# A change to a kernel

A Trainium2 kernel in raw Bass. Each change is traced through the code before it is run; then its result is given, and at the end why.

## The inputs

The reference program's inputs, by name, type and shape:

~~~text
L0_attn_x: float32 [2, 2048, 256]
L0_attn_f_in_w: float32 [1160, 256]
L0_attn_f_conv_w: float32 [640, 4]
L0_attn_f_conv_b: float32 [640]
L0_attn_f_dt_bias: float32 [8]
L0_attn_f_A_log: float32 [8]
L0_attn_f_Dp: float32 [8]
L0_attn_f_norm_w: float32 [512]
L0_attn_f_out_w: float32 [256, 512]
L0_attn_b_in_w: float32 [1160, 256]
L0_attn_b_conv_w: float32 [640, 4]
L0_attn_b_conv_b: float32 [640]
L0_attn_b_dt_bias: float32 [8]
L0_attn_b_A_log: float32 [8]
L0_attn_b_Dp: float32 [8]
L0_attn_b_norm_w: float32 [512]
L0_attn_b_out_w: float32 [256, 512]
L0_ffn_q_w: float32 [256, 256]
L0_ffn_k_w: float32 [256, 256]
L0_ffn_v_w: float32 [256, 256]
L0_ffn_out_w: float32 [256, 256]
L0_ffn_gate_w: float32 [256, 256]
L0_ffn_gate_b: float32 [256]
L0_ffn_scale_w: float32 [16, 16]
L0_ffn_n1_g: float32 [256]
L0_ffn_n1_b: float32 [256]
L0_ffn_n2_g: float32 [256]
L0_ffn_n2_b: float32 [256]
L0_ffn_moe_gate_w: float32 [256, 8]
L0_ffn_moe_gate_b: float32 [8]
L0_ffn_w1: float32 [8, 256, 512]
L0_ffn_b1: float32 [8, 512]
L0_ffn_ln_g: float32 [8, 512]
L0_ffn_ln_b: float32 [8, 512]
L0_ffn_w2: float32 [8, 512, 256]
L0_ffn_b2: float32 [8, 256]
L0_ffn_res_scale: float32 [8]
~~~

## The kernel

This version passes the check below. Parts that the changes do not touch are left out, as marked.

~~~python
from contextlib import ExitStack
import concourse.bass as bass
from concourse import mybir
from concourse.alu_op_type import AluOpType as ALU
F32 = mybir.dt.float32
BF16 = mybir.dt.bfloat16
U32 = mybir.dt.uint32
ACT = mybir.ActivationFunctionType
AX_X = mybir.AxisListType.X
P = 128
BATCH, SEQ, D = 2, 2048, 256
TOK = BATCH * SEQ
NCH = TOK // P
KD = D // P
BLK = 512
CPB = BLK // P
NBLK = TOK // BLK
BPS = SEQ // BLK
DI, NST, NH, HP = 512, 64, 8, 64
CI = DI // P
CX = (DI + 2 * NST) // P
TAPS = 4
EPS = 1e-5
AH, HD = 16, 16
# ... lines 25 to 28 left out
        self.sem, self.events, self.by, self.raised = sem, list(events), by, 0
        self.value = {e: by * (i + 1) for i, e in enumerate(self.events)}
    def up(self, *event):
        e = event[0] if len(event) == 1 else event
        assert self.events[self.raised] == e, (self.events[self.raised], e)
        self.raised += 1
        return self.sem, self.by
    def at(self, *event):
        return self.sem, self.value[event[0] if len(event) == 1 else event]
# ... lines 38 to 42 left out
    def up(self):
        self.n += 1
        return self.sem, 1
# ... lines 46 to 53 left out
    def events(self, name, events):
        return Signal(self.engine(name), events, 1)
# ... lines 56 to 71 left out
        for what, lag in stages:
# ... lines 73 to 88 left out
def norm_and_steps(nc, sems, ctx, K, io, xnT, sp, cum_dram, w_in, chan, loaded):
# ... lines 90 to 131 left out
    with nc.Block() as block:
# ... lines 133 to 144 left out
        def _(act):
# ... lines 146 to 154 left out
            nc.scalar.activation(tmp[:, :, :], tmp[:, :, :], ACT.Exp).then_inc(*act_steps.up("exp"))
# ... lines 156 to 158 left out
            nc.scalar.activation(neg_a[:, :], a_log[:, :], ACT.Exp).then_inc(*act_steps.up("a"))
            act.wait_ge(*dve_steps.at("rest"))
            nc.scalar.activation(sp["eto"][:, :, :], rest[:, :, :], ACT.Exp).then_inc(*act_steps.up("eto"))
            for r in range(2):
                o = slice(r * NST, (r + 1) * NST)
                nc.scalar.activation(sp["etot"][o, :, :].rearrange("p d (g j) -> p (d g) j", j=NH // 2),
                                     flat(totp).rearrange("p (a j r) -> p a j r", j=NH // 2, r=2)[o, :, :, r], ACT.Exp)
# ... lines 166 to 200 left out
        def _(ve):
# ... lines 202 to 205 left out
            for what, b in order:
# ... lines 207 to 211 left out
                if what == "turn":
# ... lines 213 to 215 left out
                    for i in range(CPB):
                        g = b * CPB + i
                        n = nc.vector.tensor_scalar(xn[:, b % 2, i, :], x[:, g, :], mv[:, g, 0:1], rstd[:, g:g + 1],
                                                    ALU.subtract, ALU.mult)
# ... lines 220 to 224 left out
            nc.vector.tensor_tensor(g3(raw, 0), dtp[:, :, 0, :], bias[0], ALU.add).then_inc(*own.up())
            nc.vector.tensor_tensor(g3(tmp, 1), dtp[:, :, 1, :], bias[1], ALU.add).then_inc(*dve_steps.up("tmp"))
# ... lines 227 to 237 left out
            nc.vector.scalar_tensor_tensor(sp["dt"][:, :, :], raw[:, :, :], 0.0, lg[:, :, :],
                                           ALU.max, ALU.add).then_inc(*own.up())
            ve.wait_ge(*own.last())
            for d in range(2):
                v = nc.vector.tensor_tensor(g3(da, d), g3(sp["dt"], d),
                                            neg_a[:, d * NH:(d + 1) * NH].unsqueeze(1).to_broadcast([P, NCH, NH]),
                                            ALU.mult)
# ... lines 245 to 262 left out
def mamba_order():
    yield from (("project", 0, c) for tiles in TILES_AT for c in tiles)
    yield from [("decays_to", 0, 0), ("decays", 0, 0), ("silu_x", 0, 0), ("silu_z", 0, 0), ("products", 0, 0),
                ("decays_to", 0, 1)]
    for q in range(NQ):
# ... lines 268 to 275 left out
        if more:
            yield "project", n + 1, TILES_AT[j][0]
# ... lines 278 to 286 left out
        if more:
            yield from (("project", n + 1, c) for c in TILES_AT[j][1:])
# ... lines 289 to 305 left out
def mamba(nc, sems, ctx, K, io, to_dram, cum_dram, xnT, sp, w_in, chan, loaded, acc):
# ... lines 307 to 327 left out
    S = sb("state", [P, 2, DI // 2])
# ... lines 329 to 333 left out
    up = ps("state_psum", [P, BLK])
# ... lines 335 to 343 left out
    tiles = of("project")
    users = []
    for what, n, x in order:
        if what == "project":
# ... lines 348 to 350 left out
    bank = {u: rot[i % 3] for i, u in enumerate(users)}
    before = {u: users[i - 3] for i, u in enumerate(users) if i >= 3}
    halves = [slice(r * NST, (r + 1) * NST) for r in range(2)]
# ... lines 354 to 401 left out
    with nc.Block() as block:
        @block.sync
        def _(sp_):
# ... lines 405 to 411 left out
            for q in range(NQ):
# ... lines 413 to 425 left out
                for r in range(0 if starts(q) else 2):
                    rows = cum_dram[g:g + NH, :].rearrange("(j r) t -> r j t", r=2)[r]
                    nc.sync.dma_start(heads(cum2[halves[r], q % 2, :], NH // 2, P),
# ... lines 429 to 431 left out
        def _(pe):
            for what, n, x in order:
                d, sl, ch = BLOCKS[n][0], n % 2, slice(x % CPB * P, (x % CPB + 1) * P)
                q, two = x, x % 2
                if what == "project":
# ... lines 437 to 445 left out
                    for k in range(KD):
                        m = nc.tensor.matmul(bank[user][:, :], w_in[:, k, col:col + P],
# ... lines 448 to 461 left out
                if what == "across":
# ... lines 463 to 470 left out
                    if not starts(q):
                        pe.wait_ge(*c_ready.at(q))
                        pe.wait_ge(*s_ready.at(q - 1))
                        for h in range(NH):
                            o, j = halves[h % 2], h // 2
# ... lines 476 to 481 left out
                    for r in range(2):
                        m = nc.tensor.matmul(up[halves[r], 0:DI // 2], btok[:, two, :],
# ... lines 484 to 486 left out
                if what == "project_out":
                    pe.wait_ge(*squared.at(q))
                    pe.wait_ge(*bank_read(before["rows", q]))
                    nc.tensor.matmul(bank["rows", q][:, D:D + 1], sq[:, two, 0, :], K["over_di"], start=True,
# ... lines 491 to 493 left out
                    for c in range(CI):
                        m = nc.tensor.matmul(bank["rows", q][:, 0:D], yg[:, two, c, :], w_out[d][:, c, :],
# ... lines 496 to 498 left out
        def _(act):
            for what, n, x in order:
                d, sl, q, two = BLOCKS[n][0], n % 2, x, x % 2
                if what == "project" and x < CX:
                    act.wait_ge(*projected.at(n, x))
                    act.wait_ge(*halo.at(n, x))
                    t = bank["tile", n, x]
                    nc.scalar.copy(pre[:, x, TAPS - 1:], t[:, :]).then_inc(*act_own.up())
                    act.wait_ge(*act_own.last())
                    nc.scalar.activation(t[:, :], t[:, :], ACT.Identity, bias=cbias(d, x),
                                         scale=tap(d, x, TAPS - 1)).then_inc(*conv_in.up(n, x))
                if what == "project" and CX <= x < CX + CI - 1:
# ... lines 511 to 513 left out
                    nc.scalar.copy(zs[:, sl, x - CX, :], bank["tile", n, x][:, :]).then_inc(*z_act.up(n, x))
# ... lines 515 to 535 left out
                if what == "decays_to" and not starts(q):
# ... lines 537 to 539 left out
                    nc.scalar.activation(ce[:, two, :], cum2[:, q % 2, :], ACT.Exp).then_inc(*c_spread.up(q))
                if what == "decays":
                    act.wait_ge(*clamped.at(q))
                    nc.scalar.activation(M[:, two, :], M[:, two, :], ACT.Exp).then_inc(*m_exp.up(q))
                if what == "project_out" and d == 0:
                    act.wait_ge(*rows_out.at(q))
                    act.wait_ge(*rooted.at(q))
                    nc.scalar.mul(acc[:, chunk_at(q), :], bank["rows", q][:, 0:D],
                                  rrms[:, two:two + 1]).then_inc(*acc_act.up(q))
        @block.vector
        def _(ve):
# ... lines 551 to 559 left out
            for what, n, x in order:
                d, sl, ch = BLOCKS[n][0], n % 2, slice(x % CPB * P, (x % CPB + 1) * P)
                q, two = x, x % 2
                if what == "project" and x < CX:
                    c = x
                    t = bank["tile", n, c]
                    out = xs[:, sl, c, :] if c < CI else bc[:, :]
                    ve.wait_ge(*conv_in.at(n, c))
                    for i in range(TAPS - 2, 0, -1):
                        nc.vector.scalar_tensor_tensor(t[:, :], pre[:, c, i:i + BLK], tap(d, c, i), t[:, :], ALU.mult,
                                                       ALU.add).then_inc(*own.up())
# ... lines 571 to 576 left out
                    nc.vector.scalar_tensor_tensor(out, pre[:, c, 0:BLK], tap(d, c, 0), t[:, :], ALU.mult,
                                                   ALU.add).then_inc(*conv.up(n, c))
# ... lines 579 to 585 left out
                if what == "project" and x == CX + CI - 1:
                    ve.wait_ge(*projected.at(n, x))
                    nc.vector.tensor_copy(zs[:, sl, x - CX, :], bank["tile", n, x][:, :]).then_inc(*z_dve.up(n, x))
# ... lines 589 to 598 left out
                if what == "products":
# ... lines 600 to 603 left out
                    nc.vector.tensor_tensor(heads(xdt[:, two, :], NH, HP), heads(xt[:, :], NH, HP),
                                            over_last(scan_of("dt", d, q), HP), ALU.mult).then_inc(*x_dt.up(q))
# ... lines 606 to 610 left out
                    nc.vector.tensor_tensor(mm, mm, over_mid(gb[:, 0:P], NH), ALU.mult).then_inc(*m_ready.up(q))
                if what == "across":
# ... lines 613 to 615 left out
                    else:
                        ve.wait_ge(*s_decayed.at(q))
                        v = nc.vector.tensor_tensor(S[:, two, :], up[:, 0:DI // 2], S[:, two, :], ALU.add)
# ... lines 619 to 623 left out
                    nc.vector.tensor_tensor(y, y, xd[:, sl, :, ch], ALU.add).then_inc(*y_skip.up(q))
# ... lines 625 to 630 left out
                    nc.vector.tensor_tensor(yg[:, two, :, :], y[:, :, span(0, P, d)],
                                            zs[:, sl, :, span(q % CPB * P, P, d)], ALU.mult).then_inc(*gated.up(q))
                if what == "project_out":
# ... lines 634 to 636 left out
                    nc.vector.tensor_scalar_add(ms[:, two:two + 1], bank["rows", q][:, D:D + 1],
                                                EPS).then_inc(*mean_read.up(q))
                    if d == 1:
# ... lines 640 to 642 left out
                        nc.vector.scalar_tensor_tensor(acc[:, g, :], bank["rows", q][:, 0:D], rrms[:, two:two + 1],
                                                       acc[:, g, :], ALU.mult, ALU.add).then_inc(*acc_dve.up(q))
        @block.gpsimd
        def _(po):
            for what, n, x in order:
                d, sl, ch = BLOCKS[n][0], n % 2, slice(x % CPB * P, (x % CPB + 1) * P)
                q, two = x, x % 2
                if what == "products":
                    po.wait_ge(*x_dt.at(q))
                    if q >= 2:
                        po.wait_ge(*s_summed.at(q - 2))
                    nc.gpsimd.tensor_tensor(heads(xw[:, two, :], NH, HP), heads(xdt[:, two, :], NH, HP),
                                            over_last(scan_of("eto", d, q), HP), ALU.mult).then_inc(*x_w.up(q))
                    if not starts(q):
                        po.wait_ge(*c_spread.at(q))
                        ceh = heads(ce[:, two, :], NH // 2, P)
                        nc.gpsimd.tensor_tensor(ceh, ceh, over_mid(CT[:, sl, ch], NH // 2),
                                                ALU.mult).then_inc(*c_ready.up(q))
                if what == "across":
                    if not starts(q):
                        po.wait_ge(*s_ready.at(q - 1))
                        po.wait_ge(*y_summed.at(q - 1))
                        nc.gpsimd.tensor_tensor(heads(S[:, two, :], NH // 2, HP), heads(S[:, 1 - two, :], NH // 2, HP),
                                                over_last(scan_of("etot", d, q), HP),
                                                ALU.mult).then_inc(*s_decayed.up(q))
                    po.wait_ge(*gated.at(q))
                    if q >= 2:
                        po.wait_ge(*rows_out.at(q - 2))
                    nc.gpsimd.tensor_tensor(sq[:, two, :, :], yg[:, two, :, :], yg[:, two, :, :],
                                            ALU.mult).then_inc(*pool_own.up())
                    po.wait_ge(*pool_own.last())
                    nc.gpsimd.tensor_tensor(sq[:, two, 0:2, :], sq[:, two, 0:2, :], sq[:, two, 2:4, :],
                                            ALU.add).then_inc(*pool_own.up())
                    po.wait_ge(*pool_own.last())
                    nc.gpsimd.tensor_tensor(sq[:, two, 0, :], sq[:, two, 0, :], sq[:, two, 1, :],
                                            ALU.add).then_inc(*squared.up(q))
                if what == "project_out":
                    po.wait_ge(*mean_read.at(q))
                    if q >= 2:
                        po.wait_ge(*(acc_act if BLOCKS[(q - 2) // CPB][0] == 0 else acc_dve).at(q - 2))
                    nc.gpsimd.tensor_tensor(rrms[:, two:two + 1], ms[:, two:two + 1], K["power"],
                                            ALU.pow).then_inc(*rooted.up(q))
Q_TERMS = (0, 0, 1, 1, 0, 2)
# ... lines 686 to 692 stand in the diff
KT = SEQ // P
# ... lines 694 to 703 stand in the diff
            return scope.enter_context(nc.sbuf_tensor(name, shape, dt))[:]
        self.srcT = srcT
        self.qs = sb("q_stack", [ROWS + MROWS, 2, HG, SEQ], BF16)
        self.ks = sb("k_stack", [ROWS + MROWS, 2, HG, SEQ], BF16)
        self.w_qk = sb("w_qk", [P, KD, NG, 3 * HG * HD])
        self.w_sc = sb("w_sc", [P, NG, HG * HD])
        self.raw = sb("qk_raw", [P, 2, BLK])
        self.ez = sb("q_scale", [P, BLK])
        self.parts = sb("qk_parts", [P, 2, 3, BLK], BF16)
        self.ones = sb("ones_row", [MROWS, P], BF16)
        self.qk_dram = nc.dram_tensor("qk_rows", (2, P, 3, SEQ), BF16, kind="Internal").ap()
        blocks = [(n, s) for n in range(len(GROUPS)) for s in range(SB)]
        halves = [(n, j) for n in range(len(GROUPS)) for j in range(2)]
        self.loaded = sems.dma("w_qk_load", range(2))
        self.one = sems.events("ones_row_ready", [0])
        self.ones_in = sems.dma("ones_fill", [0])
        self.projected = sems.events("qk_projected", blocks)
        self.scaled = sems.events("qk_scale_summed", halves)
# ... lines 722 to 728 stand in the diff
        self.rest = sems.events("qk_rest", blocks)
        self.low = sems.events("qk_low", blocks)
        self.rest2 = sems.events("qk_rest2", blocks)
        self.saved = [sems.dma(f"parts_save{s}", [(n, kind) for n in range(len(GROUPS)) for kind in "qk"])
                      for s in range(SB)]
        self.stacked = [sems.dma(f"stack{slot}", [(n, t, kind) for n in range(slot, len(GROUPS), 2)
                                                         for t in range(TERMS) for kind in "qk"]) for slot in range(2)]
    def blocks(self, j):
        w = HG * HD
        return [(2 * j + i, self.raw[:, i, :], self.parts[:, i, :, :], slice(i * w, (i + 1) * w)) for i in range(2)]
def split_on_tensor(nc, pe, S, n, j, what, i, bank, free):
    w = HG * HD
    b, g = GROUPS[n]
    if what == "project":
        s = 2 * j + i
        cols = slice(b * SEQ + s * BLK, b * SEQ + (s + 1) * BLK)
        if (n, s) == (0, 0):
            pe.wait_ge(*S.loaded.all())
        if free:
            pe.wait_ge(*free)
        for k in range(KD):
            m = nc.tensor.matmul(bank[:, :], S.w_qk[:, k, g, i * w:(i + 2) * w], S.srcT[:, k, cols], start=(k == 0),
                                 stop=(k == KD - 1))
        m.then_inc(*S.projected.up(n, s))
    if what == "scale":
        if free:
            pe.wait_ge(*free)
        for s, x, _, q in S.blocks(j):
            pe.wait_ge(*S.raw_in.at(n, s))
            m = nc.tensor.matmul(bank[q, :], S.w_sc[q, g, :], x[q, :], start=True, stop=True, skip_group_check=True)
        m.then_inc(*S.scaled.up(n, j))
def split_on_scalar(nc, act, S, n, j, what, i, bank):
    if what == "project":
        s = 2 * j + i
        act.wait_ge(*S.projected.at(n, s))
        if (n, j) != (0, 0):
            act.wait_ge(*(S.rest2.at(n, s - 2) if j else S.rest2.at(n - 1, s + 2)))
        nc.scalar.copy(S.raw[:, i, :], bank[:, :]).then_inc(*S.raw_in.up(n, s))
    if what == "scale":
# ... lines 768 to 774 stand in the diff
            if (n, j) != (0, 0):
                act.wait_ge(*(S.saved[s - 2].at(n, "k") if j else S.saved[s + 2].at(n - 1, "k")))
            nc.scalar.copy(p[:, 0, :], x).then_inc(*S.high.up(n, s))
    if what == "low":
# ... lines 779 to 803 stand in the diff
            nc.gpsimd.tensor_tensor(x, x, p[:, 0, :], ALU.subtract).then_inc(*S.rest.up(n, s))
    if what == "low":
        for s, x, p, _ in S.blocks(j):
            po.wait_ge(*S.low.at(n, s))
            nc.gpsimd.tensor_tensor(p[:, 2, :], x, p[:, 1, :], ALU.subtract).then_inc(*S.rest2.up(n, s))
def split_on_sync(nc, sp_, S, n, j):
    w = HG * HD
    for s, _, p, q in S.blocks(j):
        sp_.wait_ge(*S.rest2.at(n, s))
        if n >= 2:
            sp_.wait_ge(*S.stacked[n % 2].at(n - 2, TERMS - 1, "k"))
        k = slice(w - q.start, 2 * w - q.start)
        for kind, row, of in (("q", 0, q), ("k", w, k)):
            nc.sync.dma_start(S.qk_dram[n % 2, row:row + w, :, s * BLK:(s + 1) * BLK],
                              p[of, :, :]).then_inc(*S.saved[s].up(n, kind))
def stack_on_sync(nc, sp_, S, n, t, scored):
    slot = n % 2
    if t == 0:
        for s in range(SB):
            sp_.wait_ge(*S.saved[s].at(n, "k"))
        if n >= 2:
            sp_.wait_ge(*scored)
    for kind, dst, base, part in (("q", S.qs, 0, Q_TERMS[t]), ("k", S.ks, HG * HD, K_TERMS[t])):
        rows = S.qk_dram[slot, base:base + HG * HD, part, :].rearrange("(h r) c -> r h c", h=HG)
        nc.sync.dma_start(dst[t * HD:(t + 1) * HD, slot, :, :], rows).then_inc(*S.stacked[slot].up(n, t, kind))
def residual_and_values(nc, sems, ctx, K, io, mixed, srcT, S, V, src_mv, src_rstd, x1_dram, x1_saved):
    def sb(name, shape, dt=F32):
        return ctx.enter_context(nc.sbuf_tensor(name, shape, dt))
    def ps(name, shape, dt=F32):
        return ctx.enter_context(nc.psum_tensor(name, shape, dt))
    x = sb("x_again", [P, 3, CPB, D])
    src = sb("src", [P, 2, CPB, D])
    stat = sb("r_stat", [P, 2, CPB, 6])
    mv = sb("r_mv", [P, 2, CPB, 2])
    rstd = sb("r_rstd", [P, 2, CPB])
    stat2 = sb("s_stat", [P, 2, CPB, 6])
    w_v = sb("w_v", [P, KD, D])
    tbank = [ps(f"src_t{i}", [P, BLK]) for i in range(3)]
    vbank = [ps(f"v_psum{i}", [P, BLK]) for i in range(3)]
    sbank = [ps(f"split_psum{i}", [P, BLK]) for i in range(2)]
    xv = io["x"].rearrange("b (c p) d -> p (b c) d", p=P)
    flat = S.ks[ROWS:, :, :, :].rearrange("p a h c -> p (a h c)")
# ... lines 846 to 852 stand in the diff
            if 0 <= at < NBLK:
                order.append((what, at, 0, 0))
        for j, start in enumerate((5, 9)):
            order += [(what, 0, j, i) for wait, (what, i) in zip(rounds, SPLIT) if start + wait == b]
        if b == 14:
            order += [("stack", 0, 0, t) for t in range(TERMS)]
    users = [(what, n, j, i) for what, n, j, i in order if what in ("project", "scale")]
    bank = {u: sbank[i % 2] for i, u in enumerate(users)}
    before = {u: users[i - 2] for i, u in enumerate(users) if i >= 2}
    def bank_read(u):
        what, n, j, i = u
        return S.raw_in.at(n, 2 * j + i) if what == "project" else S.ez_in.at(n, j)
    x_load = [sems.dma(f"x_again{i}", range(i, NBLK, 3)) for i in range(3)]
    w_load = sems.dma("w_v_load", [0])
    one = sems.events("v_ones", [0])
    mixed_var = sems.events("mixed_variance", range(NBLK))
    mixed_rstd = sems.events("mixed_rstd", range(NBLK))
    normed = sems.events("mixed_normed", range(NBLK))
    x1 = sems.events("x1_ready", range(NBLK))
    src_var = sems.events("src_variance", range(NBLK))
    src_root = sems.events("src_rstd_ready", range(NBLK))
    src_in = sems.events("src_ready", range(NBLK))
    turned = sems.events("src_turned", turns)
    src_t = sems.events("src_t_stored", turns)
    v_summed = sems.events("v_summed", pairs)
    v_stored = sems.events("v_stored", pairs)
    own = sems.own("stage3_vector")
    with nc.Block() as block:
        @block.sync
        def _(sp_):
            for what, b, j, t in order:
                if what == "load":
                    if b >= 3:
                        sp_.wait_ge(*x1.at(b - 3))
                    nc.sync.dma_start(x[:, b % 3, :, :],
                                      xv[:, b * CPB:(b + 1) * CPB, :]).then_inc(*x_load[b % 3].up(b))
                if what == "residual":
                    c = slice(b * CPB, (b + 1) * CPB)
                    sp_.wait_ge(*x1.at(b))
                    nc.sync.dma_start(x1_dram[:, c, :], mixed[:, c, :]).then_inc(*x1_saved.up(b))
                if what == "save":
                    split_on_sync(nc, sp_, S, b, j)
                if what == "stack":
                    stack_on_sync(nc, sp_, S, b, t, None)
        @block.scalar
        def _(act):
# ... lines 899 to 904 left out
            for what, b, j, i in order:
# ... lines 906 to 910 left out
                if what == "values":
                    if b == 0:
                        act.wait_ge(*one.at(0))
                    for pair in range(b * CPB // 2, (b + 1) * CPB // 2):
                        act.wait_ge(*v_summed.at(pair))
                        for two in range(2):
                            v = nc.scalar.copy(V[:, 2 * pair + two, :, 0:HD],
                                               heads(vbank[pair % 3][:, two * D:(two + 1) * D], AH, HD))
                        v.then_inc(*v_stored.up(pair))
                if what in ("project", "scale"):
                    split_on_scalar(nc, act, S, b, j, what, i, bank[what, b, j, i])
                if what in ("high", "low"):
                    split_on_scalar(nc, act, S, b, j, what, i, None)
        @block.tensor
        def _(pe):
            for what, b, j, i in order:
# ... lines 927 to 936 left out
                if what == "values":
                    pe.wait_ge(*src_t.at(b, KD - 1))
                    if b == 0:
                        pe.wait_ge(*w_load.at(0))
                    for pair in range(b * CPB // 2, (b + 1) * CPB // 2):
                        if pair >= 3:
                            pe.wait_ge(*v_stored.at(pair - 3))
                        for two in range(2):
                            at = slice((2 * pair + two) * P, (2 * pair + two + 1) * P)
                            for k in range(KD):
                                m = nc.tensor.matmul(vbank[pair % 3][:, two * D:(two + 1) * D], srcT[:, k, at],
                                                     w_v[:, k, :], start=(k == 0), stop=(k == KD - 1),
                                                     skip_group_check=True)
                        m.then_inc(*v_summed.up(pair))
                if what in ("project", "scale"):
                    u = what, b, j, i
                    split_on_tensor(nc, pe, S, b, j, what, i, bank[u], bank_read(before[u]) if u in before else None)
        @block.vector
        def _(ve):
            nc.vector.memset(S.ones, 1.0).then_inc(*S.one.up(0))
            for what, b, j, i in order:
                c = slice(b * CPB, (b + 1) * CPB)
                two = b % 2
                if what == "mixed":
                    var_on_vector(nc, ve, own, lambda i: mixed[:, b * CPB + i, :], stat[:, two, :, :],
                                  mv[:, two, :, :], rstd[:, two, :], CPB, mixed_var.up(b))
                if what == "residual":
                    ve.wait_ge(*mixed_rstd.at(b))
                    for i in range(CPB):
                        g = b * CPB + i
                        v = nc.vector.tensor_scalar(mixed[:, g, :], mixed[:, g, :], mv[:, two, i, 0:1],
                                                    rstd[:, two, i:i + 1], ALU.subtract, ALU.mult)
                    v.then_inc(*normed.up(b))
                if what == "source":
                    ve.wait_ge(*x1.at(b))
                    var_on_vector(nc, ve, own, lambda i: mixed[:, b * CPB + i, :], stat2[:, two, :, :],
                                  src_mv[:, c, :], src_rstd[:, c], CPB, src_var.up(b))
                if what == "turn":
                    ve.wait_ge(*src_root.at(b))
                    if b >= 2:
                        ve.wait_ge(*turned.at(b - 2, KD - 1))
                    for i in range(CPB):
                        g = b * CPB + i
# ... lines 980 to 987 stand in the diff
                    nc.vector.tensor_tensor(x1_[q1, :], x1_[q1, :], S.ez[q1, :], ALU.mult).then_inc(*S.upper.up(b, j))
        @block.gpsimd
        def _(po):
            nc.gpsimd.memset(V[:, :, :, HD:HD + 1], 1.0).then_inc(*one.up(0))
            for what, b, j, i in order:
                c = slice(b * CPB, (b + 1) * CPB)
                if what == "mixed":
                    po.wait_ge(*mixed_var.at(b))
                    rsqrt_on_pool(nc, rstd[:, b % 2, :], K["power"], CPB, mixed_rstd.up(b))
                if what == "residual":
                    po.wait_ge(*normed.at(b))
                    po.wait_ge(*x_load[b % 3].at(b))
                    nc.gpsimd.tensor_tensor(mixed[:, c, :], mixed[:, c, :], x[:, b % 3, :, :],
                                            ALU.add).then_inc(*x1.up(b))
                if what == "source":
                    po.wait_ge(*src_var.at(b))
                    rsqrt_on_pool(nc, src_rstd[:, c], K["power"], CPB, src_root.up(b))
                if what in ("scale", "multiply", "high", "low"):
                    split_on_pool(nc, po, S, b, j, what, False)
UNITS = [(n, q) for n in range(len(GROUPS)) for q in range(SB)]
NU = len(UNITS)
LEAD = KT + 4
SPLIT_STEPS = 25
def attention_order():
    due = {}
    def plan(t, what):
        due.setdefault(t, []).append(what)
    total = NU * KT
    done = 3 - LEAD
    for n in range(1, len(GROUPS)):
        first = (n - 1) * SB * KT + 2
        t0 = max(first - 2 * SPLIT_STEPS, done)
        for j in range(2):
            for wait, (what, i) in zip(SPLIT_AT, SPLIT):
                plan(t0 + SPLIT_STEPS * j + wait, (what, n, j, i))
        done = t0 + 2 * SPLIT_STEPS
        for t in range(TERMS):
            plan(max(first, done) + t, ("stack", n, 0, t))
    for u in range(NU):
        plan(u * KT - LEAD + KT - 1, ("negate", u, 0, 0))
        plan(u * KT - LEAD + KT + 1, ("turn_rows", u, 0, 0))
        plan(u * KT + KT + 2, ("turn_out", u, 0, 0))
# ... lines 1030 to 1044 left out
def attention(nc, sems, ctx, K, S, V, attn):
# ... lines 1046 to 1061 left out
    splits = ("project", "scale")
    users = [step for step in order if step[0] in ("max", "turn_rows", "turn_out", *splits)]
    bank = {u: rbank[i % 3] for i, u in enumerate(users)}
    before = {u: users[i - 3] for i, u in enumerate(users) if i >= 3}
# ... lines 1066 to 1071 left out
    negated = sems.events("max_negated", range(NU))
    part_of = sems.events("max_part_ready", [(u, i) for u in range(NU) for i in range(MROWS)])
# ... lines 1074 to 1084 left out
    def bank_read(step):
        what, n, j, i = step
# ... lines 1087 to 1092 left out
        return S.raw_in.at(n, 2 * j + i) if what == "project" else S.ez_in.at(n, j)
    def back(u, k, n):
        return divmod(u * KT + k - n, KT)
    with nc.Block() as block:
        @block.sync
        def _(sp_):
            for what, u, j, i in order:
# ... lines 1100 to 1105 left out
                if what == "save":
# ... lines 1107 to 1110 left out
        def _(pe):
            pe.wait_ge(*zero.at(0))
            for step in order:
# ... lines 1114 to 1127 left out
                if what == "max":
# ... lines 1129 to 1135 left out
                    nc.tensor.matmul(bank[step][:, :], qs[0:ROWS, n % 2, h, at:at + P],
                                     ks[0:ROWS, n % 2, h, i * BLK:(i + 1) * BLK], start=True,
                                     stop=True).then_inc(*summed.up(u, k, i))
                if what == "turn_rows":
                    turned = bank[step][0:HG * MROWS, 0:BLK // 2].bitcast(BF16)
# ... lines 1141 to 1160 left out
                if what == "turn_out":
                    pe.wait_ge(*pv_out.at(u))
                    pe.wait_ge(*bank_read(before[step]))
                    for c in range(CPB):
                        t = nc.tensor.transpose(bank[step][:, c * P:(c + 1) * P], pvs[:, c * P:(c + 1) * P], K["ident"])
                    t.then_inc(*out_turned.up(u))
                if what in splits:
                    split_on_tensor(nc, pe, S, u, k, what, i, bank[step],
                                    bank_read(before[step]) if step in before else None)
        @block.scalar
        def _(act):
            for step in order:
                what, u, k, i = step
                if what == "score":
# ... lines 1175 to 1177 left out
                    nc.scalar.activation(pt[:, (k * 2 + i) % 4, :, :], ebank[i][:, :, :],
                                         ACT.Exp).then_inc(*exped.up(u, k, i))
                if what == "turn_rows":
                    act.wait_ge(*rows_turned.at(u))
                    if u >= 2:
                        act.wait_ge(*max_row[u % 2].at(u - 2, HG - 1))
                    nc.scalar.copy(mrow[:, u % 2, :],
                                   bank[step][0:HG * MROWS, 0:BLK // 2].bitcast(BF16)).then_inc(*rows_stored.up(u))
                if what == "weigh" and k == KT - 1:
                    act.wait_ge(*weighed.at(u, k, 1))
                    if u:
                        act.wait_ge(*out_turned.at(u - 1))
                    nc.scalar.copy(pvs[:, :], pv[:, :]).then_inc(*pv_out.up(u))
                if what in splits:
                    split_on_scalar(nc, act, S, u, k, what, i, bank[step])
                if what in ("high", "low"):
                    split_on_scalar(nc, act, S, u, k, what, i, None)
        @block.vector
        def _(ve):
            nc.vector.memset(pv[:, :], 0.0).then_inc(*zero.up(0))
            for step in order:
                what, u, k, i = step
                if what == "max":
                    h, c = k // CPB, k % CPB
                    ve.wait_ge(*summed.at(u, k, i))
                    if u and k == 0 and i == 0:
                        ve.wait_ge(*negated.at(u - 1))
                    nc.vector.tensor_reduce(mx[:, c * HG + h, i:i + 1], bank[step][:, :], AX_X,
                                            ALU.max).then_inc(*maxed.up(u, k, i))
                if what == "negate":
                    ve.wait_ge(*maxed.at(u, KT - 1, CPB - 1))
                    if u:
                        ve.wait_ge(*part_of.at(u - 1, MROWS - 1))
                    nc.vector.tensor_reduce(neg[:, :], mx[:, :, :], AX_X, ALU.max,
                                            negate=True).then_inc(*negated.up(u))
                if what == "turn_out":
                    n, q = UNITS[u]
                    b, g = GROUPS[n]
                    o = bank[step][:, :].rearrange("p (n w) -> p n w", w=32)
                    ve.wait_ge(*out_turned.at(u))
                    if u:
                        ve.wait_ge(*divided.at(u - 1))
                    nc.vector.reciprocal(rden[:, :].unsqueeze(2), o[:, :, HD:HD + 1]).then_inc(*denominator.up(u))
                    ve.wait_ge(*denominator.at(u))
                    for c in range(CPB):
                        v = nc.vector.tensor_tensor(heads(attn[:, b * KT + q * CPB + c, g * HG * HD:(g + 1) * HG * HD],
# ... lines 1224 to 1231 stand in the diff
                if what == "negate":
                    po.wait_ge(*negated.at(u))
                    if u:
                        po.wait_ge(*rows_turned.at(u - 1))
                    for part in range(MROWS):
                        if part:
                            po.wait_ge(*pool_own.last())
                        nc.gpsimd.tensor_copy(mparts[:, :, part], neg[:, :]).then_inc(*part_of.up(u, part))
                        if part < MROWS - 1:
                            po.wait_ge(*part_of.at(u, part))
                            nc.gpsimd.tensor_tensor(neg[:, :], neg[:, :], mparts[:, :, part],
                                                    ALU.subtract).then_inc(*pool_own.up())
                if what in ("scale", "multiply", "high", "low"):
                    split_on_pool(nc, po, S, u, j, what, True)
TILES = NCH + NE - 1
WROW = KD * FF + FT * D + 2 * FT
BROW = FF + D + 1
GATE_LOADS = ("gate_w", "attn_out_w", "router_w", "gate_b", "n1", "router_b", "iotas")
def gate_and_route(nc, sems, ctx, K, io, attn, gT, x1_dram, x1_saved, src_mv, src_rstd, wsum, pos, tile_w, tile_b,
                   to_dram, loaded, scattered):
    def sb(name, shape, dt=F32):
        return ctx.enter_context(nc.sbuf_tensor(name, shape, dt))
    def ps(name, shape, dt=F32):
        return ctx.enter_context(nc.psum_tensor(name, shape, dt))
    w_gate = sb("w_gate", [P, KD, D])
    w_o = sb("w_o", [P, KD, D])
    w_r = sb("w_router", [P, KD, NE])
    gb = sb("gate_b", [P, KD])
    rowsv = sb("rows_n1", [P, 2, D])
    b_r = sb("router_b", [P, NE])
    iota = sb("iotas", [P, NE + TILES + 1])
    oT = sb("attn_t", [P, 2, KD, BLK])
    sig = sb("gate_sig", [P, 2, BLK])
    x1 = sb("x1_block", [P, 3, CPB, D])
    res = sb("attn_res", [P, 3, CPB, D])
    stat = sb("n1_stat", [P, 2, CPB, 6])
    mv = sb("n1_mv", [P, 2, CPB, 2])
    rstd = sb("n1_rstd", [P, 2, CPB])
    xrT = sb("xr_t", [P, 2, 2, KD * P])
    logit = sb("logits", [P, NCH, NE])
    top = sb("top_v", [P, NCH, NE])
    topi = sb("top_i", [P, NCH, NE], U32)
    topf = sb("top_f", [P, NCH, 2])
# ... lines 1275 to 1286 left out
    order = list(lagged((("load", 0), ("turn", 0), ("source", 1), ("gate", 1), ("project", 2), ("norm", 3),
                         ("route", 5), ("turn_xr", 4)), NBLK))
    halves = [(b, i) for b in range(NBLK) for i in range(2)]
# ... lines 1290 to 1293 left out
    turned = sems.events("heads_turned", halves)
    heads_t = sems.events("heads_t_stored", halves)
    gate_in = sems.events("gate_summed", halves)
    sig_in = sems.events("gate_sigmoid", halves)
    gated = sems.events("gated", halves)
    src_in = sems.events("src_again", range(NBLK))
    attn_in = sems.events("attn_projected", halves)
    summed = sems.events("residual_added", halves)
# ... lines 1302 to 1304 left out
    xr_turned = sems.events("xr_turned", halves)
    xr_t = sems.events("xr_t_stored", halves)
    logit_sum = sems.events("logits_summed", halves)
# ... lines 1308 to 1312 left out
    with nc.Block() as block:
# ... lines 1314 to 1323 left out
        def _(act):
# ... lines 1325 to 1348 left out
            nc.scalar.activation(sm[:, 1, :], sm[:, 1, :], ACT.Exp).then_inc(*act_route.up(0))
        @block.tensor
        def _(pe):
            for what, b in order:
# ... lines 1353 to 1373 left out
                if what == "project":
# ... lines 1375 to 1410 left out
            nc.tensor.matmul(ranks[:, 0, :, :].rearrange("p g e -> p (g e)"), K["before"], hf, start=True, stop=True,
                             skip_group_check=True)
# ... lines 1413 to 1415 left out
        def _(ve):
            for what, b in order:
                two, three = b % 2, b % 3
                if what == "source":
                    ve.wait_ge(*x1_load[three].at(b))
                    for i in range(CPB):
                        g = b * CPB + i
                        v = nc.vector.tensor_scalar(x1[:, three, i, :], x1[:, three, i, :], src_mv[:, g, 0:1],
                                                    src_rstd[:, g:g + 1], ALU.subtract, ALU.mult)
                    v.then_inc(*src_in.up(b))
                if what == "project":
                    ve.wait_ge(*src_in.at(b))
                    for half in range(2):
                        i = slice(2 * half, 2 * half + 2)
                        ve.wait_ge(*attn_in.at(b, half))
                        nc.vector.tensor_tensor(res[:, three, i, :], x1[:, three, i, :], heads(abank[half][:, :], 2, D),
                                                ALU.add).then_inc(*summed.up(b, half))
# ... lines 1433 to 1435 left out
                if what == "norm":
# ... lines 1437 to 1439 left out
                    for i in range(CPB):
                        nc.vector.scalar_tensor_tensor(res[:, three, i, :], res[:, three, i, :], mv[:, two, i, 0:1],
                                                       rowsv[:, 0, :], ALU.subtract, ALU.mult).then_inc(*own.up())
                        ve.wait_ge(*own.last())
                        v = nc.vector.scalar_tensor_tensor(attn[:, b * CPB + i, :], res[:, three, i, :],
                                                           rstd[:, two, i:i + 1], rowsv[:, 1, :], ALU.mult, ALU.add)
                    v.then_inc(*xr_in.up(b))
                if what == "route":
                    c = slice(b * CPB, (b + 1) * CPB)
                    ve.wait_ge(*logit_sum.at(b, 1))
                    nc.vector.tensor_tensor(logit[:, c, :], lbank[two][:, c, :], over_mid(b_r[:, :], CPB),
                                            ALU.add).then_inc(*logit_in.up(b))
# ... lines 1452 to 1470 left out
            nc.vector.reciprocal(sm[:, 3, :], sm[:, 2, :]).then_inc(*own.up())
            ve.wait_ge(*own.last())
            nc.vector.tensor_tensor(sm[:, 1, :], sm[:, 1, :], sm[:, 3, :], ALU.mult).then_inc(*own.up())
            nc.vector.memset(top[:, :, :], 1.0)
            ve.wait_ge(*own.last())
            nc.vector.tensor_tensor(wsum[:, :], sm[:, 1, :], sm[:, 3, :], ALU.add)
# ... lines 1477 to 1479 left out
            for e in range(NE):
                v = nc.vector.tensor_tensor_scan(inc[:, :, e], top[:, :, e], cnt[:, :, e], 0.0, ALU.mult, ALU.add)
            v.then_inc(*own.up())
            ve.wait_ge(*own.last())
            nc.vector.tensor_scalar(exp_[:, 0, :], inc[:, NCH - 1, :], P / 2 - 0.5, 1.0 / P, ALU.add,
                                    ALU.mult).then_inc(*own.up())
            nc.vector.tensor_tensor(rank[:, :, :], ranks[:, 0, :, :], inc[:, :, :], ALU.add).then_inc(*own.up())
# ... lines 1487 to 1493 left out
            nc.vector.tensor_tensor_scan(exp_[:, 1, :], top[:, 0, :], exp_[:, 0, :], 0.0, ALU.mult,
                                         ALU.add).then_inc(*own.up())
# ... lines 1496 to 1500 left out
            nc.vector.tensor_tensor(rank[:, :, :], rank[:, :, :], over_mid(exp_[:, 2, :], NCH),
                                    ALU.add).then_inc(*own.up())
            ve.wait_ge(*own.last())
            nc.vector.tensor_tensor(rank[:, :, :], rank[:, :, :], hot[:, :, :], ALU.mult).then_inc(*own.up())
            ve.wait_ge(*own.last())
            nc.vector.tensor_reduce(sm[:, 0, :], rank[:, :, :], AX_X, ALU.add).then_inc(*own.up())
# ... lines 1507 to 1509 left out
            for e in range(NE - 1):
                ve.wait_ge(*own.last())
                nc.vector.scalar_tensor_tensor(tl[:, 0, :], iota[:, NE:NE + TILES], exp_[:, 1, e:e + 1], tl[:, 0, :],
                                               ALU.is_ge, ALU.add).then_inc(*own.up())
            ve.wait_ge(*own.last())
            nc.vector.tensor_copy(tile_b[:, :], tl[:, 0, :])
            nc.vector.tensor_scalar(tl[:, 1, :], tl[:, 0, :], float(P), iota[:, NE + TILES:], ALU.mult,
                                    ALU.add).then_inc(*own.up())
# ... lines 1518 to 1520 left out
        def _(po):
            for what, b in order:
                if what == "gate":
                    for c in range(KD):
                        po.wait_ge(*sig_in.at(b, c))
                        nc.gpsimd.tensor_tensor(gT[:, c, b * BLK:(b + 1) * BLK], oT[:, b % 2, c, :], sig[:, c, :],
                                                ALU.mult).then_inc(*gated.up(b, c))
                if what == "project":
# ... lines 1529 to 1536 left out
def experts(nc, sems, ctx, K, io, tile_w, tile_b, to_dram, from_dram, scattered, saved):
# ... lines 1538 to 1541 left out
    W = sb("expert_w", [P, RING, WROW])
# ... lines 1543 to 1578 left out
    with nc.Block() as block:
# ... lines 1580 to 1643 left out
        def _(act):
            for what, i in order:
# ... lines 1646 to 1651 left out
                if what == "second":
# ... lines 1653 to 1657 left out
                    for c in range(FT):
                        e = nc.scalar.activation(gT[:, two, c, :], gp[two][:, c * P:(c + 1) * P], ACT.Gelu,
                                                 scale=W[:, s, o + c:o + c + 1],
# ... lines 1661 to 1663 left out
        def _(ve):
            for what, i in order:
                s, two = i % RING, i % 2
                if what == "first":
# ... lines 1668 to 1671 left out
                    nc.vector.tensor_tensor(hb[:, two, :], hp[two][:, :], B[:, s, 0:FF],
                                            ALU.add).then_inc(*h_biased.up(i))
# ... lines 1674 to 1680 left out
                    nc.vector.tensor_scalar(hb[:, two, :], hb[:, two, :], mv[:, two, 0:1], rstd[:, two:two + 1],
                                            ALU.subtract, ALU.mult).then_inc(*normed.up(i))
                if what == "third":
# ... lines 1684 to 1686 left out
                    nc.vector.tensor_tensor(sel[:, two, :], op[two][:, 0:D], B[:, s, FF:FF + D],
                                            ALU.add).then_inc(*o_biased.up(i))
                    ve.wait_ge(*o_biased.at(i))
                    nc.vector.scalar_tensor_tensor(sel[:, two, :], sel[:, two, :], B[:, s, FF + D:], xg[:, s, :],
                                                   ALU.mult, ALU.add).then_inc(*done.up(i))
def finish_tokens(nc, sems, ctx, K, io, xr, wsum, pos, from_dram, x1_dram, out, saved):
# ... lines 1693 to 1717 left out
    with nc.Block() as block:
# ... lines 1719 to 1729 left out
        def _(po):
# ... lines 1731 to 1736 left out
            for what, b in order:
# ... lines 1738 to 1741 left out
                if what == "norm2":
                    rows = sel[:, b * CPB:(b + 1) * CPB, :]
                    po.wait_ge(*scaled.at(b))
                    nc.gpsimd.tensor_tensor(rows, rows, over_mid(rowsv[:, 1, :], CPB), ALU.add).then_inc(*norm2.up(b))
        @block.vector
        def _(ve):
            for what, b in order:
                rows = sel[:, b * CPB:(b + 1) * CPB, :]
                two = b % 2
                if what == "weigh":
                    ve.wait_ge(*back[b].all())
                    for g in range(b * CPB, (b + 1) * CPB):
                        v = nc.vector.scalar_tensor_tensor(sel[:, g, :], sel[:, g, :], wsum[:, g:g + 1], xr[:, g, :],
                                                           ALU.mult, ALU.add)
# ... lines 1756 to 1765 left out
                if what in ("center", "last"):
                    i = norm_of[what]
                    ve.wait_ge(*rooted[i].at(b))
                    nc.vector.scalar_tensor_tensor(shift[:, two, i, :], mv[:, two, i, :, 0], -1.0, rstd[:, two, i, :],
                                                   ALU.mult, ALU.mult).then_inc(*shifted[i].up(b))
                if what == "norm2":
# ... lines 1772 to 1774 left out
                    nc.vector.tensor_tensor(rows, rows, over_mid(rowsv[:, 0, :], CPB), ALU.mult).then_inc(*scaled.up(b))
                if what == "residual":
                    ve.wait_ge(*normed[1].at(b))
                    ve.wait_ge(*x1_load[b].at(0))
                    nc.vector.tensor_tensor(rows, rows, x1[:, b * CPB:(b + 1) * CPB, :], ALU.add).then_inc(*done.up(b))
        @block.scalar
        def _(act):
            nc.scalar.dma_start(rowsv[:, :, :], io["n2"]).then_inc(*n2_load.up(0))
            for what, b in order:
                if what in ("center", "last"):
                    i = norm_of[what]
                    act.wait_ge(*shifted[i].at(b))
                    for c in range(CPB):
                        row = sel[:, b * CPB + c, :]
                        v = nc.scalar.activation(row, row, ACT.Identity, bias=shift[:, b % 2, i, c:c + 1],
                                                 scale=rstd[:, b % 2, i, c:c + 1])
# ... lines 1791 to 1812 left out
        sems = Sems(nc)
# ... lines 1814 to 1865 left out
def layout(a):
# ... lines 1867 to 1886 left out
    q = a["q_w"].reshape(KD, P, NG, HG * HD)
    k = a["k_w"].reshape(KD, P, NG, HG * HD)
    o["w_qk"] = np.concatenate([q, k, q], axis=3).transpose(1, 0, 2, 3)
    sc = np.zeros((NG, HG, HD, HG, HD), np.float32)
    for h in range(HG):
        sc[:, h, :, h, :] = a["scale_w"].reshape(NG, HG, HD)[:, h, :, None]
    sc = sc.reshape(NG, HG * HD, HG * HD).transpose(1, 0, 2)
# ... lines 1894 to 1917 left out
~~~

## The check

Each version is built for the chip and then run in the instruction-level simulator with its race detector on. The run must end, and the outputs must be finite and agree with the reference within bounds. A version can fail by a data race, a semaphore race, a deadlock, NaN or inf, wrong values, a read of memory that it has not written, or a refusal by the build. The simulator fills memory that was never written with NaN and refuses most reads of bytes that still belong to an earlier tile.

## Change 1, to the kernel above

~~~diff
--- before.py
+++ after.py
@@ -686,7 +686,6 @@
 K_TERMS = (0, 1, 0, 1, 2, 0)
 TERMS = len(Q_TERMS)
 ROWS = TERMS * HD
-PIECES = 8
 MROWS = 3
 HG = 4
 NG = AH // HG
@@ -694,10 +693,8 @@
 VW = HD + 1
 SB = SEQ // BLK
 GROUPS = [(b, g) for b in range(BATCH) for g in range(NG)]
-SPLIT = (("project", 0), ("project", 1), ("scale", 0), *(("invert", c) for c in range(PIECES)), ("multiply", 0),
-         ("high", 0), ("low", 0), ("save", 0))
-SPLIT_AT = (0, 2, 4, *(6 + 2 * c for c in range(PIECES)), 5 + 2 * PIECES, 7 + 2 * PIECES, 8 + 2 * PIECES,
-            8 + 2 * PIECES)
+SPLIT = (("project", 0), ("project", 1), ("scale", 0), ("multiply", 0), ("high", 0), ("low", 0), ("save", 0))
+SPLIT_AT = (0, 4, 8, 10, 14, 18, 20)
 class Stacks:
     def __init__(self, nc, sems, scope, srcT):
         def sb(name, shape, dt=F32):
@@ -722,7 +719,6 @@
         self.raw_in = sems.events("qk_raw_stored", blocks)
         self.ez_in = sems.events("qk_scale_exp", halves)
         self.ez_sum = sems.events("qk_scale_sum", halves)
-        self.inverse = sems.events("qk_scale_inverse", halves)
         self.lower = sems.events("q_scaled_lower", halves)
         self.upper = sems.events("q_scaled_upper", halves)
         self.high = sems.events("qk_high", blocks)
@@ -768,7 +764,7 @@
         act.wait_ge(*S.scaled.at(n, j))
         if (n, j) != (0, 0):
             act.wait_ge(*(S.upper.at(n, 0) if j else S.upper.at(n - 1, 1)))
-        nc.scalar.activation(S.ez, bank[:, :], ACT.Exp, scale=-1.0).then_inc(*S.ez_in.up(n, j))
+        nc.scalar.activation(S.ez, bank[:, :], ACT.Tanh, scale=0.5).then_inc(*S.ez_in.up(n, j))
     if what == "high":
         act.wait_ge(*S.upper.at(n, j))
         for s, x, p, _ in S.blocks(j):
@@ -779,25 +775,18 @@
         for s, x, p, _ in S.blocks(j):
             act.wait_ge(*S.rest.at(n, s))
             nc.scalar.copy(p[:, 1, :], x).then_inc(*S.low.up(n, s))
-def split_on_vector(nc, ve, S, n, j, what, c):
-    if what == "invert":
-        w = BLK // PIECES
-        if c == 0:
-            ve.wait_ge(*S.ez_sum.at(n, j))
-        v = nc.vector.reciprocal(S.ez[:, c * w:(c + 1) * w], S.ez[:, c * w:(c + 1) * w])
-        if c == PIECES - 1:
-            v.then_inc(*S.inverse.up(n, j))
 def split_on_pool(nc, po, S, n, j, what, upper):
     (_, x0, _, q0), (_, x1, _, q1) = S.blocks(j)
     if what == "scale":
         po.wait_ge(*S.ez_in.at(n, j))
-        nc.gpsimd.tensor_scalar(S.ez, S.ez, HD ** 0.5 / 2, HD ** 0.5 / 2, ALU.mult, ALU.add).then_inc(*S.ez_sum.up(n, j))
+        nc.gpsimd.tensor_scalar(S.ez, S.ez, HD ** -0.5, HD ** -0.5, ALU.mult, ALU.add).then_inc(*S.ez_sum.up(n, j))
     if what == "multiply":
-        po.wait_ge(*S.inverse.at(n, j))
+        po.wait_ge(*S.ez_sum.at(n, j))
         nc.gpsimd.tensor_tensor(x0[q0, :], x0[q0, :], S.ez[q0, :], ALU.mult).then_inc(*S.lower.up(n, j))
         if upper:
             po.wait_ge(*S.lower.at(n, j))
             nc.gpsimd.tensor_tensor(x1[q1, :], x1[q1, :], S.ez[q1, :], ALU.mult).then_inc(*S.upper.up(n, j))
+            po.wait_ge(*S.upper.at(n, j))
     if what == "high":
         for s, x, p, _ in S.blocks(j):
             po.wait_ge(*S.high.at(n, s))
@@ -846,7 +835,7 @@
     turns = [(b, k) for b in range(NBLK) for k in range(KD)]
     pairs = range(NCH // 2)
     order = []
-    rounds = [0, 0, 1] + [1] * PIECES + [2, 3, 4, 4]
+    rounds = [0, 0, 1, 2, 3, 4, 4]
     for b in range(15):
         for lag, what in enumerate(("load", "mixed", "residual", "source", "turn", "values")):
             at = b if lag == 0 else b - lag + 1
@@ -980,8 +969,6 @@
                         v = nc.vector.tensor_scalar(src[:, two, i, :], mixed[:, g, :], src_mv[:, g, 0:1],
                                                     src_rstd[:, g:g + 1], ALU.subtract, ALU.mult)
                     v.then_inc(*src_in.up(b))
-                if what == "invert":
-                    split_on_vector(nc, ve, S, b, j, what, i)
                 if what == "multiply":
                     (_, x1_, _, q1) = S.blocks(j)[1]
                     ve.wait_ge(*S.lower.at(b, j))
@@ -1224,8 +1211,6 @@
                                                           HG, HD), o[:, c * HG:(c + 1) * HG, 0:HD],
                                                     over_last(rden[:, c * HG:(c + 1) * HG], HD), ALU.mult)
                     v.then_inc(*divided.up(u))
-                if what == "invert":
-                    split_on_vector(nc, ve, S, u, k, what, i)
         @block.gpsimd
         def _(po):
             for what, u, j, i in order:
~~~

### Trace

1. The hunks in order.
 - Constants: `PIECES` goes; `SPLIT` shrinks from 15 entries to 7; `SPLIT_AT` becomes `(0, 4, 8, 10, 14, 18, 20)`.
 - `Stacks`: the signal `inverse` goes.
 - `split_on_scalar`, "scale": `ACT.Exp, scale=-1.0` becomes `ACT.Tanh, scale=0.5`, still PSUM bank to `S.ez`.
 - `split_on_vector` goes. `split_on_pool` has new constants, "multiply" waits on `ez_sum`, and a trailing wait on `upper` is added.
 - Stage 3: `rounds` becomes `[0, 0, 1, 2, 3, 4, 4]`, and the vector call goes.
 - Attention: the vector call goes.

2. Arithmetic. HD = 16. The old path formed e = exp(-z), then 2·e + 2, then the reciprocal: 1/(2(1 + e)) = 0.5·sigmoid(z). The new path forms t = tanh(z/2), then 0.25·t + 0.25. Since 1 + tanh(z/2) = 2·sigmoid(z), this is also 0.5·sigmoid(z). At z = 0 both give 0.25. For very negative z the subtraction loses relative accuracy, but the absolute error stays around fp32 rounding of a factor no larger than 0.5. The values agree.

3. Operand legality. Tanh on ScalarE reads an fp32 PSUM bank and writes fp32 SBUF, the same operands as Exp had. The Trainium skill's page "ScalarE: Activation LUTs" puts tanh in the same set as exp. Another choice of set would cost only a load, since the back end places one before each activation that needs it. The GpSimd `tensor_scalar` keeps its form with two immediates and touches SBUF only.

4. Who writes `S.ez` before "multiply" reads it on Pool? Pool itself does, under `.then_inc(*S.ez_sum.up(n, j))`. Pool's eight cores are not held by program order, so a wait is wanted; `po.wait_ge(*S.ez_sum.at(n, j))` is that wait, with value j + 1 for n = 0 and 2n + j + 1 in general. No reciprocal stands between any more.

5. Removed wait: DVE used to wait on `ez_sum` in "invert". Does its stage 3 multiply still see finished `S.ez` and `raw[:, 1, :]`? DVE runs `ve.wait_ge(*S.lower.at(b, j))`. Pool issues the `lower` multiply only after its wait on `ez_sum`. Pool's sum followed `ez_in`, ACT's Tanh followed `scaled`, and the PE's last scale matmul followed `raw_in` for both blocks. The chain therefore reaches DVE through `lower`, for both buffers. DVE writes partitions 64 to 127 of `raw[:, 1, :]`, while Pool's lower multiply writes partitions 0 to 63 of `raw[:, 0, :]`.

6. Is the next write of `S.ez` safe? For (0, 1), ACT waits on `S.upper.at(0, 0)`; for (1, 0) on `S.upper.at(0, 1)`; for the last half (7, 1) on `S.upper.at(7, 0)`. Each `upper` follows a wait on `lower`, so both readers have finished. Pool's in-place sum then waits on `ez_in`.

7. The added `po.wait_ge(*S.upper.at(n, j))` follows the instruction that increments it on the same queue, and only where `upper` is true. In stage 3 the call passes False, so Pool never waits there for DVE at this spot. In attention it waits for its own completed multiply, which depends on nothing later. It cannot block for ever.

8. Stage 3 schedule. `zip(rounds, SPLIT)` pairs 7 with 7: project 0, project 0, scale 1, multiply 2, high 3, low 4, save 4. The old 15 rounds gave those steps the same rounds. For j = 0 they fall at b = 5, 5, 6, 7, 8, 9, 9; for j = 1 at 9, 9, 10, 11, 12, 13, 13. At b = 9 the j = 0 "low" precedes the j = 1 "project", since j is the outer loop. ACT's wait on `S.rest2.at(0, s - 2)` thus names an earlier step. The stack steps at b = 14 follow the last save. "values" waits on `src_t` for blocks 0 and 1 before b = 5's projections, and for blocks 2 and 3 before b = 9's.

9. Stage 3 banks. The users are still project, project, scale, project, project, scale, on `sbank` 0, 1, 0, 1, 0, 1. The first scale waits on `raw_in` of block 0. "invert" was never in `users`, so rotation and predecessors do not move.

10. Attention schedule. KT = 16, LEAD = 20, SPLIT_STEPS = 25. For n = 1, first = 2 and t0 = max(-48, -17) = -17. Half 0 falls at -17, -13, -9, -7, -3, 1, 3; half 1 at 8, 12, 16, 18, 22, 26, 28. The stacks are at 33 to 38, and the first maximum for group 1 is due around 64 - 20 = 44. For n = 2, t0 = 33, so save j = 0 is at 53, after the stack of group 0. For n = 7, t0 = 386 - 50 = 336, saves are at 356 and 381, and stacks start at 386. The save moved from offset 24 to 20 and still follows "low" at 18.

11. Could the new project and scale positions close a cycle on `rbank`? PE takes `bank_read(before[step])`, where `before` is three users back in the very list that assigns `i % 3`, both rebuilt from the new order. For project the release is `raw_in`, given by ACT in that step; for scale it is `ez_in`, likewise. ACT's project copy needs `rest2` from the previous half's "low", seven positions earlier (offset 18 against 25). Its "high" needs `upper` (10 before 14) and the previous half's save, issued on the sync queue at offset 20 before 39. Waits point to the same or an earlier step, and within a step the chain runs PE, ACT, Pool. The merge lines 1030 to 1044 are left out, so the exact interleaving with "max" is unseen.

12. Is `raw` safe between Pool's and ACT's uses? The lower multiply overwrites what PE's scale read, and is behind `scaled` through `ez_in`. ACT's "high" waits on `upper`; Pool's subtraction waits on `high`; "low" waits on `rest`. All these lines stand.

13. Signal order. `ez_sum`, `lower` and `upper` are raised once per half, in (n, j) order, since halves never overlap (20 < 25). `raw_in` is raised for s = 0, 1, 2, 3, so the assertion in `up` holds. No printed line still names `inverse`, `invert` or `PIECES`.

14. Weighing. No printed line yields a fault. The riskiest new access is DVE's stage 3 read of `S.ez`, now written by Pool and Tanh with no direct wait of its own; `ve.wait_ge(*S.lower.at(b, j))` closes it, with Pool's `ez_sum` wait behind it. The remaining risk is the unseen merge of the attention order. The forecast is a pass.

Verdict before the run: it passes the check (chance of passing: 91 in 100).

### Result

The version passed the check. It also gave the right result on a Trainium2 chip.

## Why change 1 passed

A near version failed with a data race:

~~~text
RaceCondition: Serialization hazard (Pool instruction with Q7 core 0 reading SBUF partitions 64-79 then Pool instruction with Q7 core 4 reading SBUF partitions 64-79): the earlier instruction is Pool instruction #494 and engine Pool is only synchronized with Pool instructions through #493 when the current instruction issues; two Q7 cores both reading, or both writing, the same 16 SBUF partitions at the same time can corrupt data and hang the Pool engine (seen on trn2 hardware). Make the Pool engine wait for the earlier instruction's completion before it issues the current one.
Earlier instruction:
[cut]
~~~

From that version to this one:

~~~diff
--- before.py
+++ after.py
@@ -787,4 +787,5 @@
             po.wait_ge(*S.lower.at(n, j))
             nc.gpsimd.tensor_tensor(x1[q1, :], x1[q1, :], S.ez[q1, :], ALU.mult).then_inc(*S.upper.up(n, j))
+            po.wait_ge(*S.upper.at(n, j))
     if what == "high":
         for s, x, p, _ in S.blocks(j):
~~~

Pool's upper multiply takes `x1[q1, :]` and `S.ez[q1, :]` from partition 64, so Q7 core 0 reads partitions 64-79. A Pool operand starting at partition 0 gives those partitions to core 4. The message states the rule: two cores reading the same 16 partitions at once can corrupt data and hang Pool, so Pool must wait for the earlier instruction.

The near version differs only by lacking `po.wait_ge(*S.upper.at(n, j))`. The missing completion matches instruction #494, with Pool synchronized only through #493. The later instruction is likely the first `tensor_copy` of "negate", reading `neg`; the message does not name it and `neg`'s shape is not printed. "high" is covered: Pool waits on `S.high`, which ACT raises after waiting on `S.upper`.

By the printed plan, for n = 1, j = 0, multiply is at -17 + 10 = -7 and high at -3, while "negate" for u = 0 is at -20 + 15 = -5. The waits on `negated` and, for later units, `rows_turned` do not cover the upper multiply. In the old plan multiply and high stood at offsets 21 and 23, and no negate time 16u - 5 fell from one to the other, so the schedule protected it. The added wait now does.

The trace in hindsight. The forecast was right, but no step tested the risk that mattered. Step 7 showed that the added `S.upper` wait cannot block, yet gave no reason for it, and step 4 applied cross-core ordering only to `S.ez`. The move of "multiply" against "negate" was never checked.

Step 14 is false in "The riskiest new access is DVE's stage 3 read of `S.ez`": that was already closed by `lower`, while the near run fails on Pool's unwaited read of partitions 64-79.

The other numbers recount correctly. Step 11 rested on left-out merge lines; the pass settles its deadlock doubt for the simulator, and the chip run gave the right result.

To carry over. When a schedule change moves a Pool instruction whose operands start at partition 64, list the Pool instructions that can now follow it and check for a wait on its completion before any whose operands start at partition 0 and cover the same partitions, even if both only read.
